# A change to a kernel

A Trainium2 kernel in raw Bass. Each change is traced through the code before it is run; then its result is given, and at the end why.

## The inputs

From the reference program:

~~~python
kernel_name = 'mk_macaron_d1_jaxref_r8_60652c'
_drawn_inputs = setup_inputs
def setup_inputs(seed: int=0):
    np.random.seed(seed)
    _w = jnp.asarray
    def _L0_attn_setup():
        import jax, jax.numpy as jnp
        import numpy as np
        B, S, D = (4, 256, 128)
        key = jax.random.key(seed)
        k1, k2, k3, k4 = jax.random.split(key, 4)
        x = jax.random.normal(k1, (B, S, D), dtype=jnp.float32)
        Qw = jax.random.normal(k2, (D, D), dtype=jnp.float32) / 40
        Kw = jax.random.normal(k3, (D, D), dtype=jnp.float32) / 40
        Vw = jax.random.normal(k4, (D, D), dtype=jnp.float32) / 40
        return {'x': x, 'Qw': Qw, 'Kw': Kw, 'Vw': Vw}
    _L0_attn_in = _L0_attn_setup()
    def _L0_ffn_setup():
        import jax, jax.numpy as jnp
        import numpy as np
        B, S, D, H, E = (2, 256, 128, 512, 8)
        key = jax.random.key(seed)
        k0, k1, k2, k3 = jax.random.split(key, 4)
        x = jax.random.normal(k0, (B, S, D), dtype=jnp.float32)
        router_w = jax.random.normal(k1, (E, D), dtype=jnp.float32) * 0.02
        w1 = jax.random.normal(k2, (E, D, H), dtype=jnp.float32) * 0.02
        w2 = jax.random.normal(k3, (E, H, D), dtype=jnp.float32) * 0.02
        return {'x': x, 'router_w': router_w, 'w1': w1, 'w2': w2}
    _L0_ffn_in = _L0_ffn_setup()
    _d = {'L0_attn_x': _L0_attn_in['x'], 'L0_attn_Qw': _L0_attn_in['Qw'], 'L0_attn_Kw': _L0_attn_in['Kw'], 'L0_attn_Vw': _L0_attn_in['Vw'], 'L0_ffn_router_w': _L0_ffn_in['router_w'], 'L0_ffn_w1': _L0_ffn_in['w1'], 'L0_ffn_w2': _L0_ffn_in['w2']}
    _x0 = _d['L0_attn_x']
    _d['L0_attn_x'] = jax.random.normal(jax.random.fold_in(jax.random.key(seed), 1), (4, 512, 128), dtype=_x0.dtype)
    del _x0
    return _d
def setup_inputs(seed=0):
    import zlib
    import numpy as np
    out = dict(_drawn_inputs(seed))
    spreads = {}
    factors = {'L0_attn_Qw': 8.0, 'L0_attn_Kw': 8.0}
    for name, (base, spread) in spreads.items():
        noise = np.random.default_rng([zlib.crc32(name.encode()), seed]).standard_normal(out[name].shape)
        drawn = base * np.exp(spread * noise) if base else spread * noise
        out[name] = jnp.asarray(drawn.astype(out[name].dtype))
    for name, factor in factors.items():
        out[name] = (out[name] * factor).astype(out[name].dtype)
    return out
~~~

## The kernel

This version passes the check below. Parts that the changes do not touch are left out, as marked.

~~~python
from contextlib import ExitStack
from itertools import chain
import concourse.bass as bass
from concourse import mybir
F32 = mybir.dt.float32
BF16 = mybir.dt.bfloat16
I32 = mybir.dt.int32
ALU = mybir.AluOpType
ACT = mybir.ActivationFunctionType
AX = mybir.AxisListType.X
P = 128
D = 128
H = 512
E = 8
TOP = 2
BATCH, SEQ = 4, 512
TILES = BATCH * SEQ // P
GROUPS = 2
GT = TILES // GROUPS
HALF = GT // 2
HC = H // P
MAX_BLOCKS = (GT * P * TOP + (P - 1) * E) // P
LAG = 2
UNROLL = 4
HEAD = LAG + UNROLL + (MAX_BLOCKS - LAG - UNROLL) % UNROLL
MIDDLE = LAG + (MAX_BLOCKS - LAG) % UNROLL
LONG_HEAD = HEAD + 2 * UNROLL
BLOCKS = GROUPS * MAX_BLOCKS
LN_EPS = 1e-5
TOPK_EPS = 1e-9
SCORE_SCALE = float(D) ** -0.5
MASKED = -3.0e38
RSQRT_MAGIC = float(0x5F3759DF)
NEWTON_STEPS = 3
def macaron(nc, x, q_w, k_w, v_w, router_w, w1, w2, out):
    with ExitStack() as ctx:
        def sb(name, shape, dt=F32):
            return ctx.enter_context(nc.sbuf_tensor(name, shape, dt))
        def sem(name):
            return ctx.enter_context(nc.semaphore(name))
        slots_in = [nc.dram_tensor(f"slots_in{g}", (MAX_BLOCKS * P, D), F32).ap() for g in range(GROUPS)]
        slots_out = [nc.dram_tensor(f"slots_out{g}", (MAX_BLOCKS * P, D), F32).ap() for g in range(GROUPS)]
        ROWS = TOP * GT * P
        final_rows = nc.dram_tensor("final_rows", (ROWS + MAX_BLOCKS * P, D), F32).ap()
        row_table = nc.dram_tensor("row_table", (P * MAX_BLOCKS, 1), I32).ap()
        w1_sb, w2_sb = sb("w1_sb", [P, E * H]), sb("w2_sb", [P, E * H])
        qw, kw, vw = sb("qw", [P, D]), sb("kw", [P, D]), sb("vw", [P, D])
        router_rows, router_T = sb("router_rows", [E, D]), sb("router_T", [P, E])
        ident, ident16 = sb("ident", [P, P]), sb("ident16", [P, P], BF16)
        before16 = sb("before16", [P, P], BF16)
        ones16 = sb("ones16", [P, P], BF16)
        causal16 = sb("causal16", [P, P], BF16)
        rev_e = sb("rev_e", [P, E])
        block_floor = sb("block_floor", [P, E, GT])
        block_no = sb("block_no", [1, MAX_BLOCKS, E - 1])
        zeros = sb("zeros", [P, MAX_BLOCKS * D])
        token_row = sb("token_row", [P, TOP, GT], I32)
        spare_row = sb("spare_row", [P, MAX_BLOCKS], I32)
        xs = sb("xs", [P, TILES, D])
        xn = [sb(f"xn{g}", [P, GT, D]) for g in range(GROUPS)]
        stats = [sb(f"stats{g}", [P, GT, 6]) for g in range(GROUPS)]
        moments = sb("moments", [P, TILES, 2])
        var_eps, rstd, newton = sb("var_eps", [P, TILES]), sb("rstd", [P, TILES]), sb("newton", [P, TILES])
        half_bits = sb("half_bits", [P, TILES], I32)
        nT = [sb(f"nT{g}", [P, 2, HALF * P]) for g in range(GROUPS)]
        logit, shifted, expd = sb("logit", [P, GT, E]), sb("shifted", [P, GT, E]), sb("expd", [P, GT, E])
# ... lines 67 to 70 left out
        prob1, prob2, den = sb("prob1", [P, GT]), sb("prob2", [P, GT]), sb("den", [P, GT])
        gate = [sb(f"gate{g}", [P, TOP, GT]) for g in range(GROUPS)]
        over = sb("over", [P, E, GT])
        n_blocks, last_block, first_block = sb("n_blocks", [P, E]), sb("last_block", [P, E]), sb("first_block", [P, E])
        slot = sb("slot", [P, GT, E])
        slot_f = sb("slot_f", [P, TOP, GT])
        slot_of = [sb(f"slot_of{g}", [P, TOP, GT], I32) for g in range(GROUPS)]
        slot_in_block, block_of = sb("slot_in_block", [P, TOP, GT], I32), sb("block_of", [P, TOP, GT], I32)
        table_at = sb("table_at", [P, TOP, GT], I32)
        row_of = sb("row_of", [P, MAX_BLOCKS], I32)
        past = sb("past", [1, MAX_BLOCKS, E - 1])
        expert_f = sb("expert_f", [1, MAX_BLOCKS])
        expert_at = sb("expert_at", [1, BLOCKS], I32)
        xb = [sb(f"xb{k}", [P, D]) for k in range(UNROLL)]
        xT = [sb(f"xT{k}", [P, P]) for k in range(2)]
        w1_block = [sb(f"w1_block{k}", [P, H]) for k in range(2)]
        act = [sb(f"act{k}", [P, H]) for k in range(2)]
        yb = [sb(f"yb{k}", [P, D]) for k in range(UNROLL)]
        y_rows = [sb(f"y_rows{g}", [P, GT, TOP, D]) for g in range(GROUPS)]
        QT, KT = [sb(f"QT{h}", [P, SEQ]) for h in range(2)], [sb(f"KT{h}", [P, SEQ]) for h in range(2)]
        V = [sb(f"V{h}", [P, HALF, D]) for h in range(2)]
# ... lines 92 to 95 left out
        bank = [ctx.enter_context(nc.psum_tensor(f"bank{k}", [P, 512], F32)) for k in range(8)]
# ... lines 97 to 104 left out
        consts, zeros_set, slots_zeroed = sem("consts"), sem("zeros_set"), [sem(f"slots_zeroed{g}") for g in range(GROUPS)]
        router_T_ps, router_T_sb = sem("router_T_ps"), sem("router_T_sb")
        dve_step = sem("dve_step")
        normed, nT_written, nT_copied = sem("normed"), sem("nT_written"), sem("nT_copied")
        logits_ready = sem("logits_ready")
        shifted_ready, expd_ready = sem("shifted_ready"), sem("expd_ready")
        picked_ready, ranked = sem("picked_ready"), sem("ranked")
        slotted, routed = sem("slotted"), sem("routed")
        table_spare, table_placed, table_written = sem("table_spare"), sem("table_placed"), sem("table_written")
        table_loaded = sem("table_loaded")
        final_stored = [sem(f"final_stored{k}") for k in range(UNROLL)]
        final_loaded = [sem(f"final_loaded{q}") for q in range(GT // 2)]
        scattered = [sem(f"scattered{g}") for g in range(GROUPS)]
        gathered = [[sem(f"gathered{g}_{t}") for t in range(GT)] for g in range(GROUPS)]
        x_loaded = [sem(f"x_loaded{k}") for k in range(UNROLL)]
        y_stored = [sem(f"y_stored{k}") for k in range(UNROLL)]
        xT_ready, xT_copied = sem("xT_ready"), sem("xT_copied")
        w1_copied = sem("w1_copied")
        h_ready, act_ready = sem("h_ready"), sem("act_ready")
        y_ready, y_copied = sem("y_ready"), sem("y_copied")
        def pair(name):
            return [sem(f"{name}{h}") for h in range(2)]
# ... lines 127 to 134 left out
        NORM_OF_ROUTE = [0, 1, 3, 5]
        NORM_OF_ATTEND = [2, 4]
        def nT_ps(n, h):
            return bank[6] if n == NORM_OF_ROUTE[3] else bank[h]
        def group_of_norm(n):
            return NORM_OF_ROUTE.index(n) % GROUPS if n in NORM_OF_ROUTE else NORM_OF_ATTEND.index(n)
        TRANSPOSES_BESIDE = 3
        LOGITS_BESIDE = 5
        RANKS_BESIDE = 8
        FIRST_COMBINE = MAX_BLOCKS + LAG + UNROLL
        FIRST_RANKS_BESIDE = 3
        ALONE = 0
        def nth(c, i):
            return c + UNROLL * i
        def uses(c, i):
            return c // UNROLL + 1 + i
        def run_steps(eng, m, step, table=None, head=HEAD, middle=MIDDLE, beside=None, at_switch=None):
            base = m * BLOCKS
            def steps(first, n, i):
                more = []
                if table:
                    regs, lag = table
                    b0, b1 = max(first - lag, 0), min(first + n - lag, BLOCKS)
                    offsets = regs[:max(b1 - b0, 0)]
                    if offsets:
                        eng.load(offsets, expert_at[0:1, bass.ds(b0 + UNROLL * i, b1 - b0)])
                    more = [{b: eng.snap(reg, min_val=0, max_val=(E - 1) * H)
                             for b, reg in zip(range(b0, b1), offsets)}]
                for s in range(first, first + n):
                    last = s - BLOCKS if first >= BLOCKS else -1
                    step([L for L in range(LAG + 1) if last < L <= s], base + s, s, i, *more)
                    if beside and i is ALONE:
                        beside(s)
            def alone(first, end):
                for s in range(first, end, UNROLL):
                    steps(s, min(UNROLL, end - s), ALONE)
            def loop(first, end):
                if first < end:
                    with eng.Fori(0, (end - first) // UNROLL) as i:
                        steps(first, UNROLL, i)
            alone(0, head)
            loop(head, MAX_BLOCKS)
            if at_switch:
                at_switch()
            alone(MAX_BLOCKS, MAX_BLOCKS + middle)
            loop(MAX_BLOCKS + middle, BLOCKS)
            alone(BLOCKS, BLOCKS + LAG)
        @block.sync
        def _(sp):
            x_tiles = x.rearrange("b (t p) d -> p (b t) d", p=P)
            for g in range(GROUPS):
                for h in range(2):
                    t0 = g * GT + h * HALF
                    sp.dma_start(xs[:, t0:t0 + HALF, :], x_tiles[:, t0:t0 + HALF, :]).then_inc(x_in[g][h], 16)
                if g == 0:
                    sp.dma_start(router_rows[:], router_w).then_inc(router_in, 16)
            for e in range(0, E, 2):
                sp.dma_start(w1_sb[:, e * H:(e + 2) * H].rearrange("d (e h) -> d e h", h=H),
                             w1[e:e + 2].rearrange("e d h -> d e h")).then_inc(w1_in, 16)
            for e in range(0, E, 2):
                sp.dma_start(w2_sb[:, e * H:(e + 2) * H].rearrange("p (e c d) -> p e c d", c=HC, d=D),
                             w2[e:e + 2].rearrange("e (c p) d -> p e c d", p=P)).then_inc(w2_in, 16)
            for dst, src in ((qw, q_w), (kw, k_w), (vw, v_w)):
                sp.dma_start(dst[:], src).then_inc(attn_w_in, 16)
            def load(g, b, c, i):
                k = c % UNROLL
                if c >= UNROLL:
                    sp.wait_ge(xT_ready, nth(c, i) - UNROLL + 1)
                sp.dma_start(xb[k][:], slots_in[g][bass.ds(b * P, P), :]).then_inc(x_loaded[k], 16)
            def store(g, b, c, i):
                k = c % UNROLL
                sp.wait_ge(y_copied, nth(c, i) + 1)
                sp.dma_start(slots_out[g][bass.ds(b * P, P), :], yb[k][:]).then_inc(y_stored[k], 16)
            def expert_phase(m):
                base = m * BLOCKS
                def step(s, i):
                    for b, move in ((s + UNROLL, load), (s - LAG, store)):
                        if move is store and m == 1 and b >= MAX_BLOCKS:
                            continue
                        if 0 <= b < BLOCKS:
                            g = b // MAX_BLOCKS
                            move(g, b - g * MAX_BLOCKS + UNROLL * i, base + b, i)
                def steps(first, end):
                    for s in range(first, end):
                        step(s, ALONE)
                def loop(first, end):
                    with sp.Fori(0, (end - first) // UNROLL) as i:
                        for j in range(UNROLL):
                            step(first + j, i)
                sp.wait_ge(scattered[0], 16 * TOP * GT * (m + 1))
                for b in range(UNROLL):
                    load(0, b, base + b, ALONE)
                steps(0, HEAD)
                loop(HEAD, MAX_BLOCKS - UNROLL)
                sp.wait_ge(scattered[1], 16 * TOP * GT * (m + 1))
                steps(MAX_BLOCKS - UNROLL, MAX_BLOCKS + MIDDLE)
                loop(MAX_BLOCKS + MIDDLE, BLOCKS - UNROLL)
                steps(BLOCKS - UNROLL, BLOCKS + LAG)
            expert_phase(0)
            expert_phase(1)
            o_tiles = out.rearrange("b (t p) d -> p (b t) d", p=P)
            for k in range(UNROLL):
                stored = len([b for b in range(MAX_BLOCKS) if b % UNROLL == k])
                sp.wait_ge(final_stored[k], 16 * stored)
            final_tiles = final_rows[0:ROWS, :].rearrange("(k t p) d -> p t k d", p=P, k=TOP)
            for q in range(GT // 2):
                t = slice(2 * q, 2 * q + 2)
                for k in range(TOP):
                    sp.dma_start(y_rows[1][:, t, k, :], final_tiles[:, t, k, :]).then_inc(final_loaded[q], 16)
            for t in range(0, TILES, 2):
                sp.wait_ge(combined, TILES + t + 2)
                sp.dma_start(o_tiles[:, t:t + 2, :], xs[:, t:t + 2, :]).then_inc(out_stored, 16)
            sp.wait_ge(out_stored, 16 * TILES // 2)
        @block.gpsimd
        def _(pool):
            pool.memset(zeros[:], 0.0).then_inc(zeros_set, 1)
            pool.memset(ident[:], 0.0).then_inc(consts, 1)
            pool.memset(ident16[:], 0.0).then_inc(consts, 1)
            pool.memset(before16[:], 1.0).then_inc(consts, 1)
            pool.memset(ones16[:], 1.0).then_inc(consts, 1)
            pool.memset(causal16[:], 0.0).then_inc(consts, 1)
            pool.wait_ge(consts, 5)
            for m in (ident, ident16):
                pool.affine_select(out=m[:], in_=m[:], compare_op=ALU.not_equal, fill=1.0, base=0,
                                   pattern=[[-1, P]], channel_multiplier=1).then_inc(consts, 1)
            pool.affine_select(out=before16[:], in_=before16[:], compare_op=ALU.is_gt, fill=0.0, base=0,
                               pattern=[[1, P]], channel_multiplier=-1).then_inc(consts, 1)
            pool.affine_select(out=causal16[:], in_=causal16[:], compare_op=ALU.is_ge, fill=MASKED, base=0,
                               pattern=[[-1, P]], channel_multiplier=1).then_inc(consts, 1)
            pool.iota(rev_e[:], [[-1, E]], base=E, channel_multiplier=0,
                      allow_small_or_imprecise_dtypes=True).then_inc(consts, 1)
            pool.iota(block_floor[:], [[0, E], [P, GT]], base=0, channel_multiplier=0,
                      allow_small_or_imprecise_dtypes=True).then_inc(consts, 1)
            pool.iota(block_no[:], [[1, MAX_BLOCKS], [0, E - 1]], base=0, channel_multiplier=0,
                      allow_small_or_imprecise_dtypes=True).then_inc(consts, 1)
            pool.iota(token_row[:], [[GT * P, TOP], [P, GT]], base=0, channel_multiplier=1).then_inc(consts, 1)
            pool.iota(spare_row[:], [[P, MAX_BLOCKS]], base=ROWS, channel_multiplier=1).then_inc(consts, 1)
            pool.wait_ge(zeros_set, 1)
            for g in range(GROUPS):
                pool.dma_start(slots_in[g].rearrange("(p n) d -> p (n d)", p=P), zeros[:]).then_inc(slots_zeroed[g], 16)
            def scatter(r):
                g = r % GROUPS
                if r < GROUPS:
                    pool.wait_ge(slots_zeroed[g], 16)
                pool.wait_ge(slotted, r + 1)
                for t in range(GT):
                    for k in range(TOP):
                        pool.indirect_dma_start(
                            slots_in[g], bass.IndirectOffsetOnAxis(ap=slot_of[g][:, k, t:t + 1], axis=0),
                            xn[g][:, t, :], None).then_inc(scattered[g], 16)
            def gather(p):
                g = p % GROUPS
                for k in range(UNROLL):
                    done = len([G for G in range((p + 1) * MAX_BLOCKS) if G % UNROLL == k])
                    pool.wait_ge(y_stored[k], 16 * done)
                for t in range(GT):
                    for k in range(TOP):
                        pool.indirect_dma_start(
                            y_rows[g][:, t, k, :], None, slots_out[g],
                            bass.IndirectOffsetOnAxis(ap=slot_of[g][:, k, t:t + 1], axis=0)
                        ).then_inc(gathered[g][t], 16)
                        yield
            def write_row_table():
                pool.wait_ge(table_spare, 16)
                pool.wait_ge(table_placed, 1)
                for t in range(GT):
                    for k in range(TOP):
                        pool.indirect_dma_start(
                            row_table, bass.IndirectOffsetOnAxis(ap=table_at[:, k, t:t + 1], axis=0),
                            token_row[:, k, t:t + 1], None).then_inc(table_written, 16)
                pool.wait_ge(table_written, 16 * TOP * GT)
                pool.dma_start(row_of[:], row_table.rearrange("(p b) o -> p (b o)", p=P)).then_inc(table_loaded, 16)
                pool.wait_ge(table_loaded, 16)
            def store_final(b):
                G = BLOCKS + MAX_BLOCKS + b
                pool.wait_ge(y_copied, G + 1)
                pool.indirect_dma_start(
                    final_rows, bass.IndirectOffsetOnAxis(ap=row_of[:, b:b + 1], axis=0),
                    yb[G % UNROLL][:], None).then_inc(final_stored[b % UNROLL], 16)
            scatter(0)
            scatter(1)
            for p in range(GROUPS):
                for _ in gather(p):
                    pass
            scatter(2)
            pool.dma_start(row_table.rearrange("(p b) o -> p (b o)", p=P), spare_row[:]).then_inc(table_spare, 16)
            scatter(3)
            write_row_table()
            returning = gather(2)
            for b in range(MAX_BLOCKS):
                store_final(b)
                if b > 0:
                    next(returning, None)
        @block.scalar
        def _(sc):
            def copy_nT(n, h):
                g, idx = group_of_norm(n), 2 * n + h
                sc.wait_ge(nT_written, idx + 1)
                nc.scalar.copy(nT[g][:, h, :], nT_ps(n, h)[:]).then_inc(nT_copied, 1)
            def exp_logits(r):
                sc.wait_ge(shifted_ready, r + 1)
                nc.scalar.activation(expd[:], shifted[:], ACT.Exp).then_inc(expd_ready, 1)
            offset_regs = [sc.alloc_register(f"offset_act{n}") for n in range(UNROLL)]
            def expert_step(stages, c, s, i, offset):
                if 0 in stages:
                    G, k = nth(c, i), c % 2
                    if c >= 2:
                        sc.wait_ge(h_ready, G - 1)
                    nc.scalar.copy(w1_block[k][:], w1_sb[:, bass.ds(offset[s], H)]).then_inc(w1_copied, 1)
                if 1 in stages:
                    G, k = nth(c - 1, i), (c - 1) % 2
# ... lines 346 to 349 left out
            def expert_phase(m, **beside):
                sc.wait_ge(routed, GROUPS * m + 1)
                run_steps(sc, m, expert_step, table=(offset_regs, 0),
                          at_switch=lambda: sc.wait_ge(routed, GROUPS * (m + 1)), **beside)
            def project(a):
                for h in range(2):
                    sc.wait_ge(q_written[h], a + 1)
                    nc.scalar.copy(QT[h][:], q_ps[h][:]).then_inc(q_copied[h], 1)
                    sc.wait_ge(v_written[h], a + 1)
                    nc.scalar.copy(V[h][:].rearrange("p t d -> p (t d)"), v_ps[:]).then_inc(v_copied[h], 1)
            def attend(a):
                def soften(i, h):
                    n, t, w = HALF * a + i, GT * a + HALF * h + i, (i + 1) * P
                    sc.wait_ge(bias_ready[h], n + 1)
                    if n >= 2:
                        sc.wait_ge(pT_written[h], n - 1)
                    nc.scalar.activation(probs[h][n % 2][:, 0:w], s_ps[h][n % 2][:, 0:w], ACT.Exp,
                                         bias=exp_bias[:, t:t + 1], scale=SCORE_SCALE,
                                         accum_out=row_sum[:, t:t + 1]).then_inc(exped[h], 1)
                def copy_pT(i, h):
                    n, w = HALF * a + i, (i + 1) * P
                    sc.wait_ge(pT_written[h], n + 1)
                    if n:
                        sc.wait_ge(o_written[h], n)
                    nc.scalar.copy(probs_T[h][:, 0:w], pT_ps[h][:, 0:w]).then_inc(pT_copied[h], 1)
                units = [(i, h) for i in range(HALF) for h in range(2)]
                soften(*units[0])
                soften(*units[1])
                for u in range(GT):
                    if u + 2 < GT:
                        soften(*units[u + 2])
                    copy_pT(*units[u])
            def copy_both(n):
                copy_nT(n, 0)
                copy_nT(n, 1)
            sc.wait_ge(router_T_ps, 1)
            nc.scalar.copy(router_T[:], router_ps[:, 0:E]).then_inc(router_T_sb, 1)
            copy_both(NORM_OF_ROUTE[0])
            exp_logits(0)
# ... lines 389 to 399 left out
            attend(1)
            def route_last(s):
                if s == TRANSPOSES_BESIDE:
                    copy_nT(NORM_OF_ROUTE[3], 0)
                if s == TRANSPOSES_BESIDE + 1:
                    copy_nT(NORM_OF_ROUTE[3], 1)
                if s == LOGITS_BESIDE:
                    exp_logits(3)
            expert_phase(1, head=LONG_HEAD, beside=route_last)
        @block.vector
        def _(dve):
            v = nc.vector
            steps = [0]
            counts = [0]
            def then(ins):
                ins.then_inc(dve_step, 1)
                steps[0] += 1
                dve.wait_ge(dve_step, steps[0])
                return ins
            def tile_stats(t):
                v.bn_stats(stats[t // GT][:, t % GT, :], xs[:, t, :]).then_inc(counted, 1)
                counts[0] += 1
            ln_work = var_eps, half_bits, rstd, newton
            def normalise(*norms):
                dve.wait_ge(counted, counts[0])
                tiles = [(n, t) for n in norms for t in range(GT)]
                for j, (n, t) in enumerate(tiles):
                    last = v.bn_aggr(moments[:, j, :], stats[group_of_norm(n)][:, t, :])
                then(last)
                var_eps, half_bits, rstd, newton = (a[:, 0:len(tiles)] for a in ln_work)
                then(v.tensor_scalar(var_eps, moments[:, 0:len(tiles), 1], LN_EPS, None, ALU.add))
                then(v.tensor_scalar(half_bits, var_eps.bitcast(I32), 1, None, ALU.logical_shift_right))
                then(v.tensor_scalar(rstd.bitcast(I32), half_bits, -1.0, RSQRT_MAGIC, ALU.mult, ALU.add))
                yield
                for k in range(NEWTON_STEPS):
                    if k == 2:
                        yield
                    then(v.tensor_tensor(newton, rstd, rstd, ALU.mult))
                    then(v.scalar_tensor_tensor(newton, newton, -0.5, var_eps, ALU.mult, ALU.mult))
                    then(v.scalar_tensor_tensor(rstd, newton, 1.5, rstd, ALU.add, ALU.mult))
                for j, (n, t) in enumerate(tiles):
                    if j and j % HALF == 0:
                        yield
                    g = group_of_norm(n)
                    v.tensor_scalar(xn[g][:, t, :], xs[:, g * GT + t, :], moments[:, j, 0:1], rstd[:, j:j + 1],
                                    ALU.subtract, ALU.mult).then_inc(normed, 1)
                dve.wait_ge(normed, (norms[-1] + 1) * GT)
                yield
            def per_tile(a):
                return a[:].unsqueeze(2).to_broadcast([P, GT, E])
# ... lines 450 to 454 left out
            def route(r):
                g = r % GROUPS
                dve.wait_ge(logits_ready, r + 1)
                then(v.tensor_copy(logit[:], logit_ps.rearrange("p (t e) -> p t e", e=E)))
                then(v.tensor_reduce(top[:], logit[:], AX, ALU.max))
                v.tensor_tensor(shifted[:], logit[:], per_tile(top), ALU.subtract).then_inc(shifted_ready, 1)
                yield
                pick_top(logit, pick1)
                dve.wait_ge(shifted_ready, r + 1)
                yield
                then(v.scalar_tensor_tensor(logit2[:], pick1[:], MASKED, logit[:], ALU.mult, ALU.add))
                then(v.tensor_reduce(top[:], logit2[:], AX, ALU.max))
                pick_top(logit2, pick2)
                v.tensor_tensor(picked16[:], pick1[:], pick2[:], ALU.add).then_inc(picked_ready, 1)
                yield
                dve.wait_ge(ranked, r + 1)
                then(v.tensor_tensor(over[:], count_ps.unsqueeze(2).to_broadcast([P, E, GT]),
                                     block_floor[:], ALU.is_gt))
                then(v.tensor_reduce(n_blocks[:], over[:], AX, ALU.add))
                then(v.tensor_tensor_scan(last_block[:], n_blocks[:], n_blocks[:], 0.0, ALU.add, ALU.bypass))
                then(v.tensor_tensor(first_block[:], last_block[:], n_blocks[:], ALU.subtract))
                then(v.scalar_tensor_tensor(
                    slot[:], first_block[:].unsqueeze(1).to_broadcast([P, GT, E]), float(P),
                    rank_ps.rearrange("p (t e) -> p t e", e=E), ALU.mult, ALU.add))
                yield
                for k, chosen in enumerate((pick1, pick2)):
                    then(v.tensor_tensor(work[:], slot[:], chosen[:], ALU.mult))
                    then(v.tensor_reduce(slot_f[:, k, :], work[:], AX, ALU.add))
                v.tensor_copy(slot_of[g][:], slot_f[:]).then_inc(slotted, 1)
                if r == 3:
                    dve.wait_ge(slotted, r + 1)
                    v.tensor_scalar(slot_in_block[:], slot_of[g][:], P - 1, None, ALU.bitwise_and)
                    then(v.tensor_scalar(block_of[:], slot_of[g][:], P.bit_length() - 1, None,
                                         ALU.logical_shift_right))
                    v.scalar_tensor_tensor(table_at[:], slot_in_block[:], float(MAX_BLOCKS), block_of[:],
                                           ALU.mult, ALU.add).then_inc(table_placed, 1)
                yield
                then(v.tensor_tensor(past[:], block_no[:],
                                     last_block[0:1, 0:E - 1].unsqueeze(1).to_broadcast([1, MAX_BLOCKS, E - 1]),
                                     ALU.is_ge))
                then(v.tensor_reduce(expert_f[:], past[:], AX, ALU.add))
                v.tensor_scalar(expert_at[:, g * MAX_BLOCKS:(g + 1) * MAX_BLOCKS], expert_f[:], float(H), None, ALU.mult).then_inc(routed, 1)
                dve.wait_ge(routed, r + 1)
                yield
            def gates(r):
                g = r % GROUPS
                dve.wait_ge(expd_ready, r + 1)
                then(v.tensor_reduce(den[:], expd[:], AX, ALU.add))
                then(v.reciprocal(prob1[:], den[:]))
                then(v.tensor_tensor(work[:], expd[:], pick2[:], ALU.mult))
                then(v.tensor_reduce(prob2[:], work[:], AX, ALU.add))
                yield
                then(v.tensor_tensor(prob2[:], prob2[:], prob1[:], ALU.mult))
                then(v.scalar_tensor_tensor(den[:], prob1[:], TOPK_EPS, prob2[:], ALU.add, ALU.add))
                then(v.reciprocal(den[:], den[:]))
                then(v.scalar_tensor_tensor(gate[g][:, 0, :], prob1[:], 0.5, den[:], ALU.mult, ALU.mult))
                then(v.scalar_tensor_tensor(gate[g][:, 1, :], prob2[:], 0.5, den[:], ALU.mult, ALU.mult))
                yield
            def beside(pieces):
                return lambda s: next(pieces, None)
            def rest(pieces):
                for _ in pieces:
                    pass
            def expert_step(stages, c, s, i):
                m = c // BLOCKS if s < BLOCKS else (c - LAG) // BLOCKS
                if 0 in stages:
                    G, k = nth(c, i), c % 2
                    dve.wait_ge(xT_ready, G + 1)
                    if c >= 2:
                        dve.wait_ge(h_ready, G - 1)
                    v.tensor_copy(xT[k][:], xT_ps[k][:, 0:P]).then_inc(xT_copied, 1)
                if 2 in stages:
                    c2 = c - 2
                    G, k = nth(c2, i), c2 % UNROLL
                    dve.wait_ge(y_ready, G + 1)
                    b = s - LAG - MAX_BLOCKS
                    if m == 1 and b >= UNROLL:
                        dve.wait_ge(final_stored[b % UNROLL], 16 * (b // UNROLL + i))
                    elif c2 >= UNROLL:
                        dve.wait_ge(y_stored[k], 16 * (uses(c2, i) - 1))
                    v.tensor_copy(yb[k][:], y_ps[c2 % 2][:, 0:D]).then_inc(y_copied, 1)
            def combine(p, t):
                g = p % GROUPS
                tile = xs[:, g * GT + t, :]
                if p == 3:
                    dve.wait_ge(final_loaded[t // 2], 16 * TOP)
                else:
                    dve.wait_ge(gathered[g][t], 16 * TOP * (p // GROUPS + 1))
                then(v.scalar_tensor_tensor(tile, y_rows[g][:, t, 0, :], gate[g][:, 0, t:t + 1], tile,
                                            ALU.mult, ALU.add))
                v.scalar_tensor_tensor(tile, y_rows[g][:, t, 1, :], gate[g][:, 1, t:t + 1], tile,
                                       ALU.mult, ALU.add).then_inc(combined, 1)
            def combine_and_count(p, t):
                combine(p, t)
                dve.wait_ge(combined, p * GT + t + 1)
                tile_stats(p * GT + t)
            def copy_keys(a):
                for h in range(2):
                    dve.wait_ge(k_written[h], a + 1)
                    v.tensor_copy(KT[h][:], k_ps[h][:]).then_inc(k_copied[h], 1)
            def attend(a, beside):
                def maxima(i, h):
                    n, t, w = HALF * a + i, GT * a + HALF * h + i, (i + 1) * P
                    dve.wait_ge(scored[h], n + 1)
                    then(v.reduce_max(neg_max[:, t:t + 1], s_ps[h][n % 2][:, 0:w], AX, negate=True))
                    v.tensor_scalar(exp_bias[:, t:t + 1], neg_max[:, t:t + 1], SCORE_SCALE, None,
                                    ALU.mult).then_inc(bias_ready[h], 1)
                def finish(i, h):
                    n, t = HALF * a + i, GT * a + HALF * h + i
                    dve.wait_ge(exped[h], n + 1)
                    then(v.reciprocal(row_inv[:, t:t + 1], row_sum[:, t:t + 1]))
                    dve.wait_ge(o_written[h], n + 1)
                    v.scalar_tensor_tensor(xs[:, t, :], o_ps[h][:, 0:D], row_inv[:, t:t + 1],
                                           xs[:, t, :], ALU.mult, ALU.add).then_inc(attended[h], 1)
                    beside(2 * i + h)
                    dve.wait_ge(attended[h], n + 1)
                    tile_stats(t)
                units = [(i, h) for i in range(HALF) for h in range(2)]
                for u in range(3):
                    maxima(*units[u])
                for u in range(GT):
                    if u + 3 < GT:
                        maxima(*units[u + 3])
                    finish(*units[u])
            dve.wait_ge(consts, 14)
            for t in range(GT):
                if t % HALF == 0:
                    dve.wait_ge(x_in[0][t // HALF], 16)
                tile_stats(t)
            rest(normalise(NORM_OF_ROUTE[0]))
            rest(route(0))
            rest(gates(0))
            for t in range(GT):
                if t % HALF == 0:
                    dve.wait_ge(x_in[1][t // HALF], 16)
                tile_stats(GT + t)
            rest(normalise(NORM_OF_ROUTE[1]))
            pieces = chain(route(1), gates(1))
            def beside_first(s):
                if s < MAX_BLOCKS:
                    next(pieces, None)
                elif s == MAX_BLOCKS:
                    rest(pieces)
                    dve.wait_ge(scattered[0], 16 * TOP * GT)
                elif 0 <= s - FIRST_COMBINE < GT:
                    combine_and_count(0, s - FIRST_COMBINE)
                elif s >= FIRST_COMBINE + GT:
                    next(norm_pieces, None)
# ... lines 603 to 607 left out
            for t in range(HALF, GT):
                combine_and_count(1, t)
            dve.wait_ge(scattered[1], 16 * TOP * GT)
            rest(normalise(NORM_OF_ROUTE[2], NORM_OF_ATTEND[1]))
            rest(route(2))
            copy_keys(1)
            attend(1, beside(gates(2)))
            pieces = chain(normalise(NORM_OF_ROUTE[3]), iter([None]),
                           route(3), gates(3))
            run_steps(dve, 1, expert_step, head=LONG_HEAD, middle=MIDDLE + UNROLL, beside=beside(pieces))
            for p in (2, 3):
                for t in range(GT):
                    combine(p, t)
        @block.tensor
        def _(pe):
            offset_regs = [pe.alloc_register(f"offset_pe{n}") for n in range(UNROLL)]
            def transpose_normed(n, h):
# ... lines 625 to 633 left out
            def transpose_both(n):
                transpose_normed(n, 0)
                transpose_normed(n, 1)
# ... lines 637 to 657 left out
            def expert_phase(m, **beside):
                def step(stages, c, s, i, offset):
                    if 0 in stages:
                        G, k = nth(c, i), c % 2
                        pe.wait_ge(x_loaded[c % UNROLL], 16 * uses(c, i))
                        if c >= 2:
                            pe.wait_ge(xT_copied, G - 1)
                        nc.tensor.transpose(xT_ps[k][:, 0:P], xb[c % UNROLL][:], ident[:]).then_inc(xT_ready, 1)
                    if 1 in stages:
                        c1 = c - 1
                        G, k = nth(c1, i), c1 % 2
                        pe.wait_ge(xT_copied, G + 1)
                        pe.wait_ge(w1_copied, G + 1)
                        if c1 >= 2:
                            pe.wait_ge(act_ready, G - 1)
                        for q in range(HC):
                            mm = nc.tensor.matmul(h_ps[k][:, q * P:(q + 1) * P], w1_block[k][:, q * P:(q + 1) * P],
                                                  xT[k][:], start=True, stop=True)
                        mm.then_inc(h_ready, 1)
                    if 2 in stages:
                        c2 = c - 2
                        G, k = nth(c2, i), c2 % 2
                        at = offset[s - 2]
                        pe.wait_ge(act_ready, G + 1)
                        if c2 >= 2:
                            pe.wait_ge(y_copied, G - 1)
                        for q in range(HC):
                            mm = nc.tensor.matmul(y_ps[k][:, 0:D], act[k][:, q * P:(q + 1) * P],
                                                  w2_sb[:, bass.ds(at + q * D, D)], start=(q == 0), stop=(q == HC - 1))
                        mm.then_inc(y_ready, 1)
                pe.wait_ge(routed, GROUPS * m + 1)
                run_steps(pe, m, step, table=(offset_regs, LAG),
                          at_switch=lambda: pe.wait_ge(routed, GROUPS * (m + 1)), **beside)
            def project(a, h):
                pe.wait_ge(nT_copied, 2 * NORM_OF_ATTEND[a] + h + 1)
                x_T = nT[a][:, h, :]
                nc.tensor.matmul(q_ps[h][:], qw[:], x_T, start=True, stop=True).then_inc(q_written[h], 1)
                nc.tensor.matmul(k_ps[h][:], kw[:], x_T, start=True, stop=True).then_inc(k_written[h], 1)
                if h:
                    pe.wait_ge(v_copied[0], a + 1)
# ... lines 698 to 701 left out
            def attend(a):
                def score(i, h):
                    n, w = HALF * a + i, (i + 1) * P
                    if i >= 2:
                        pe.wait_ge(exped[h], n - 1)
                    bank_s = s_ps[h][n % 2]
                    nc.tensor.matmul(bank_s[:, 0:w], QT[h][:, i * P:w], KT[h][:, 0:w], start=True, stop=True,
                                     skip_group_check=True)
                    nc.tensor.matmul(bank_s[:, i * P:w], ident16[:], causal16[:], start=False, stop=True,
                                     skip_group_check=True).then_inc(scored[h], 1)
                def transpose_probs(i, h):
                    n = HALF * a + i
                    pe.wait_ge(exped[h], n + 1)
                    if i:
                        pe.wait_ge(pT_copied[h], n)
                    for j in range(i + 1):
                        mm = nc.tensor.transpose(pT_ps[h][:, j * P:(j + 1) * P],
                                                 probs[h][n % 2][:, j * P:(j + 1) * P], ident[:])
                    mm.then_inc(pT_written[h], 1)
                def mix(i, h):
                    n = HALF * a + i
                    pe.wait_ge(pT_copied[h], n + 1)
                    if i:
                        pe.wait_ge(attended[h], n)
                    for j in range(i + 1):
                        mm = nc.tensor.matmul(o_ps[h][:, 0:D], probs_T[h][:, j * P:(j + 1) * P], V[h][:, j, :],
                                              start=(j == 0), stop=(j == i))
                    mm.then_inc(o_written[h], 1)
                for h in range(2):
                    pe.wait_ge(q_copied[h], a + 1)
                    pe.wait_ge(k_copied[h], a + 1)
                pe.wait_ge(v_copied[1], a + 1)
                units = [(i, h) for i in range(HALF) for h in range(2)]
                for u in range(3):
                    score(*units[u])
                transpose_probs(*units[0])
                for u in range(GT):
                    if u + 3 < GT:
                        score(*units[u + 3])
                    if u + 1 < GT:
                        transpose_probs(*units[u + 1])
                    mix(*units[u])
            pe.wait_ge(consts, 14)
            pe.wait_ge(router_in, 16)
            nc.tensor.transpose(router_ps[:, 0:E], router_rows[:], ident[0:E, 0:E]).then_inc(router_T_ps, 1)
# ... lines 747 to 753 left out
            expert_phase(0, beside=lambda s: ranks(1) if s == FIRST_RANKS_BESIDE else None)
            pe.wait_ge(y_copied, BLOCKS)
            pe.wait_ge(attn_w_in, 48)
            transpose_both(NORM_OF_ATTEND[0])
# ... lines 758 to 782 left out
_INS = ['L0_attn_x', 'L0_attn_Qw', 'L0_attn_Kw', 'L0_attn_Vw', 'L0_ffn_router_w', 'L0_ffn_w1', 'L0_ffn_w2']
def kernel(**inputs):
# ... lines 785 to 790 left out
    for name in _INS:
        a = _np.ascontiguousarray(inputs[name])
        arrays[f"in_{name}"] = a
        args.append(nc.dram_tensor(f"in_{name}", a.shape, _mybir.dt.from_np(a.dtype), kind="ExternalInput").ap())
    out = nc.dram_tensor("out", inputs['L0_attn_x'].shape, _mybir.dt.float32, kind="ExternalOutput").ap()
# ... lines 796 to 799 left out
~~~

## The check

Each version is built for the chip and then run in the instruction-level simulator with its race detector on. The run must end, and the outputs must be finite and agree with the reference within bounds. A version can fail by a data race, a semaphore race, a deadlock, NaN or inf, wrong values, a read of memory that it has not written, or a refusal by the build. The simulator fills memory that was never written with NaN and refuses most reads of bytes that still belong to an earlier tile. The race detector takes semaphore waits and drains, with what follows from them, as order. Queue order serves between TensorE's matmuls and transposes, except in the row-tile case below; on another engine it does not order a compute instruction's write after an earlier compute instruction's read, whatever the distance. It also counts as data races, when nothing orders them, two engines on one PSUM bank and 32-partition quadrant, reads included; two matmuls from different row tiles of one tiling mode into one bank and quadrant; and two Pool instructions in which different Q7 cores both read or both write the same 16 partitions, the cores being counted from each operand's start partition. A wait on an engine's compute instruction covers its earlier compute instructions. Most reads of SBUF or PSUM bytes last written under another tensor's name are refused, padding included.

## Change 1, to the kernel above

~~~diff
--- before.py
+++ after.py
@@ -42,7 +42,7 @@
         slots_out = [nc.dram_tensor(f"slots_out{g}", (MAX_BLOCKS * P, D), F32).ap() for g in range(GROUPS)]
         ROWS = TOP * GT * P
         final_rows = nc.dram_tensor("final_rows", (ROWS + MAX_BLOCKS * P, D), F32).ap()
-        row_table = nc.dram_tensor("row_table", (P * MAX_BLOCKS, 1), I32).ap()
+        numbered_slots = nc.dram_tensor("numbered_slots", (MAX_BLOCKS * P, D + 1), F32).ap()
         w1_sb, w2_sb = sb("w1_sb", [P, E * H]), sb("w2_sb", [P, E * H])
         qw, kw, vw = sb("qw", [P, D]), sb("kw", [P, D]), sb("vw", [P, D])
         router_rows, router_T = sb("router_rows", [E, D]), sb("router_T", [P, E])
@@ -54,10 +54,10 @@
         block_floor = sb("block_floor", [P, E, GT])
         block_no = sb("block_no", [1, MAX_BLOCKS, E - 1])
         zeros = sb("zeros", [P, MAX_BLOCKS * D])
-        token_row = sb("token_row", [P, TOP, GT], I32)
-        spare_row = sb("spare_row", [P, MAX_BLOCKS], I32)
+        numbered = sb("numbered", [P, MAX_BLOCKS, D + 1])
         xs = sb("xs", [P, TILES, D])
-        xn = [sb(f"xn{g}", [P, GT, D]) for g in range(GROUPS)]
+        xn_numbered = [sb(f"xn_numbered{k}", [P, GT, D + 1]) for k in range(TOP)]
+        xn = [sb("xn0", [P, GT, D]), xn_numbered[0][:, :, 0:D]]
         stats = [sb(f"stats{g}", [P, GT, 6]) for g in range(GROUPS)]
         moments = sb("moments", [P, TILES, 2])
         var_eps, rstd, newton = sb("var_eps", [P, TILES]), sb("rstd", [P, TILES]), sb("newton", [P, TILES])
@@ -75,13 +75,12 @@
         slot = sb("slot", [P, GT, E])
         slot_f = sb("slot_f", [P, TOP, GT])
         slot_of = [sb(f"slot_of{g}", [P, TOP, GT], I32) for g in range(GROUPS)]
-        slot_in_block, block_of = sb("slot_in_block", [P, TOP, GT], I32), sb("block_of", [P, TOP, GT], I32)
-        table_at = sb("table_at", [P, TOP, GT], I32)
-        row_of = sb("row_of", [P, MAX_BLOCKS], I32)
         past = sb("past", [1, MAX_BLOCKS, E - 1])
         expert_f = sb("expert_f", [1, MAX_BLOCKS])
         expert_at = sb("expert_at", [1, BLOCKS], I32)
-        xb = [sb(f"xb{k}", [P, D]) for k in range(UNROLL)]
+        xb_numbered = [sb(f"xb_numbered{k}", [P, D + 1]) for k in range(UNROLL)]
+        xb = [a[:, 0:D] for a in xb_numbered]
+        row_of = [sb(f"row_of{k}", [P, 1], I32) for k in range(UNROLL)]
         xT = [sb(f"xT{k}", [P, P]) for k in range(2)]
         w1_block = [sb(f"w1_block{k}", [P, H]) for k in range(2)]
         act = [sb(f"act{k}", [P, H]) for k in range(2)]
@@ -110,8 +109,8 @@
         shifted_ready, expd_ready = sem("shifted_ready"), sem("expd_ready")
         picked_ready, ranked = sem("picked_ready"), sem("ranked")
         slotted, routed = sem("slotted"), sem("routed")
-        table_spare, table_placed, table_written = sem("table_spare"), sem("table_placed"), sem("table_written")
-        table_loaded = sem("table_loaded")
+        numbered_set, slots_numbered = sem("numbered_set"), sem("slots_numbered")
+        second_copied, row_known = sem("second_copied"), sem("row_known")
         final_stored = [sem(f"final_stored{k}") for k in range(UNROLL)]
         final_loaded = [sem(f"final_loaded{q}") for q in range(GT // 2)]
         scattered = [sem(f"scattered{g}") for g in range(GROUPS)]
@@ -143,6 +142,7 @@
         RANKS_BESIDE = 8
         FIRST_COMBINE = MAX_BLOCKS + LAG + UNROLL
         FIRST_RANKS_BESIDE = 3
+        LAST_GROUP = 2 * BLOCKS - MAX_BLOCKS
         ALONE = 0
         def nth(c, i):
             return c + UNROLL * i
@@ -198,9 +198,13 @@
                 sp.dma_start(dst[:], src).then_inc(attn_w_in, 16)
             def load(g, b, c, i):
                 k = c % UNROLL
-                if c >= UNROLL:
+                last = c >= LAST_GROUP
+                if c >= LAST_GROUP + UNROLL:
+                    sp.wait_ge(row_known, c - LAST_GROUP + UNROLL * i - UNROLL + 1)
+                elif c >= UNROLL:
                     sp.wait_ge(xT_ready, nth(c, i) - UNROLL + 1)
-                sp.dma_start(xb[k][:], slots_in[g][bass.ds(b * P, P), :]).then_inc(x_loaded[k], 16)
+                here, source = (xb_numbered[k], numbered_slots) if last else (xb[k], slots_in[g])
+                sp.dma_start(here[:], source[bass.ds(b * P, P), :]).then_inc(x_loaded[k], 16)
             def store(g, b, c, i):
                 k = c % UNROLL
                 sp.wait_ge(y_copied, nth(c, i) + 1)
@@ -267,11 +271,16 @@
                       allow_small_or_imprecise_dtypes=True).then_inc(consts, 1)
             pool.iota(block_no[:], [[1, MAX_BLOCKS], [0, E - 1]], base=0, channel_multiplier=0,
                       allow_small_or_imprecise_dtypes=True).then_inc(consts, 1)
-            pool.iota(token_row[:], [[GT * P, TOP], [P, GT]], base=0, channel_multiplier=1).then_inc(consts, 1)
-            pool.iota(spare_row[:], [[P, MAX_BLOCKS]], base=ROWS, channel_multiplier=1).then_inc(consts, 1)
+            for k in range(TOP):
+                pool.iota(xn_numbered[k][:, :, D], [[P, GT]], base=k * GT * P, channel_multiplier=1,
+                          allow_small_or_imprecise_dtypes=True).then_inc(consts, 1)
             pool.wait_ge(zeros_set, 1)
             for g in range(GROUPS):
                 pool.dma_start(slots_in[g].rearrange("(p n) d -> p (n d)", p=P), zeros[:]).then_inc(slots_zeroed[g], 16)
+            pool.memset(numbered[:], 0.0).then_inc(numbered_set, 1)
+            pool.wait_ge(numbered_set, 1)
+            pool.iota(numbered[:, :, D], [[1, MAX_BLOCKS]], base=ROWS, channel_multiplier=MAX_BLOCKS,
+                      allow_small_or_imprecise_dtypes=True).then_inc(numbered_set, 1)
             def scatter(r):
                 g = r % GROUPS
                 if r < GROUPS:
@@ -279,9 +288,12 @@
                 pool.wait_ge(slotted, r + 1)
                 for t in range(GT):
                     for k in range(TOP):
+                        here, rows = slots_in[g], xn[g][:, t, :]
+                        if r == 3:
+                            here, rows = numbered_slots, xn_numbered[k][:, t, :]
                         pool.indirect_dma_start(
-                            slots_in[g], bass.IndirectOffsetOnAxis(ap=slot_of[g][:, k, t:t + 1], axis=0),
-                            xn[g][:, t, :], None).then_inc(scattered[g], 16)
+                            here, bass.IndirectOffsetOnAxis(ap=slot_of[g][:, k, t:t + 1], axis=0),
+                            rows, None).then_inc(scattered[g], 16)
             def gather(p):
                 g = p % GROUPS
                 for k in range(UNROLL):
@@ -294,32 +306,24 @@
                             bass.IndirectOffsetOnAxis(ap=slot_of[g][:, k, t:t + 1], axis=0)
                         ).then_inc(gathered[g][t], 16)
                         yield
-            def write_row_table():
-                pool.wait_ge(table_spare, 16)
-                pool.wait_ge(table_placed, 1)
-                for t in range(GT):
-                    for k in range(TOP):
-                        pool.indirect_dma_start(
-                            row_table, bass.IndirectOffsetOnAxis(ap=table_at[:, k, t:t + 1], axis=0),
-                            token_row[:, k, t:t + 1], None).then_inc(table_written, 16)
-                pool.wait_ge(table_written, 16 * TOP * GT)
-                pool.dma_start(row_of[:], row_table.rearrange("(p b) o -> p (b o)", p=P)).then_inc(table_loaded, 16)
-                pool.wait_ge(table_loaded, 16)
             def store_final(b):
                 G = BLOCKS + MAX_BLOCKS + b
+                pool.wait_ge(row_known, b + 1)
                 pool.wait_ge(y_copied, G + 1)
                 pool.indirect_dma_start(
-                    final_rows, bass.IndirectOffsetOnAxis(ap=row_of[:, b:b + 1], axis=0),
+                    final_rows, bass.IndirectOffsetOnAxis(ap=row_of[G % UNROLL][:], axis=0),
                     yb[G % UNROLL][:], None).then_inc(final_stored[b % UNROLL], 16)
             scatter(0)
+            pool.wait_ge(numbered_set, 2)
+            pool.dma_start(numbered_slots.rearrange("(p n) d -> p n d", p=P), numbered[:]).then_inc(slots_numbered, 16)
             scatter(1)
             for p in range(GROUPS):
                 for _ in gather(p):
                     pass
             scatter(2)
-            pool.dma_start(row_table.rearrange("(p b) o -> p (b o)", p=P), spare_row[:]).then_inc(table_spare, 16)
+            pool.wait_ge(slots_numbered, 16)
+            pool.wait_ge(second_copied, GT // 2)
             scatter(3)
-            write_row_table()
             returning = gather(2)
             for b in range(MAX_BLOCKS):
                 store_final(b)
@@ -403,9 +407,13 @@
                     copy_nT(NORM_OF_ROUTE[3], 0)
                 if s == TRANSPOSES_BESIDE + 1:
                     copy_nT(NORM_OF_ROUTE[3], 1)
-                if s == LOGITS_BESIDE:
-                    exp_logits(3)
+                q = s - TRANSPOSES_BESIDE - 2
+                if 0 <= q < GT // 2:
+                    pair_of_tiles = slice(2 * q, 2 * q + 2)
+                    nc.scalar.copy(xn_numbered[1][:, pair_of_tiles, 0:D],
+                                   xn[1][:, pair_of_tiles, :]).then_inc(second_copied, 1)
             expert_phase(1, head=LONG_HEAD, beside=route_last)
+            exp_logits(3)
         @block.vector
         def _(dve):
             v = nc.vector
@@ -481,13 +489,6 @@
                     then(v.tensor_tensor(work[:], slot[:], chosen[:], ALU.mult))
                     then(v.tensor_reduce(slot_f[:, k, :], work[:], AX, ALU.add))
                 v.tensor_copy(slot_of[g][:], slot_f[:]).then_inc(slotted, 1)
-                if r == 3:
-                    dve.wait_ge(slotted, r + 1)
-                    v.tensor_scalar(slot_in_block[:], slot_of[g][:], P - 1, None, ALU.bitwise_and)
-                    then(v.tensor_scalar(block_of[:], slot_of[g][:], P.bit_length() - 1, None,
-                                         ALU.logical_shift_right))
-                    v.scalar_tensor_tensor(table_at[:], slot_in_block[:], float(MAX_BLOCKS), block_of[:],
-                                           ALU.mult, ALU.add).then_inc(table_placed, 1)
                 yield
                 then(v.tensor_tensor(past[:], block_no[:],
                                      last_block[0:1, 0:E - 1].unsqueeze(1).to_broadcast([1, MAX_BLOCKS, E - 1]),
@@ -523,6 +524,12 @@
                     if c >= 2:
                         dve.wait_ge(h_ready, G - 1)
                     v.tensor_copy(xT[k][:], xT_ps[k][:, 0:P]).then_inc(xT_copied, 1)
+                    b = s - MAX_BLOCKS
+                    if m == 1 and b >= 0:
+                        k = c % UNROLL
+                        if b >= UNROLL:
+                            dve.wait_ge(final_stored[b % UNROLL], 16 * (b // UNROLL + i))
+                        v.tensor_copy(row_of[k][:], xb_numbered[k][:, D:D + 1]).then_inc(row_known, 1)
                 if 2 in stages:
                     c2 = c - 2
                     G, k = nth(c2, i), c2 % UNROLL
@@ -612,9 +619,9 @@
             rest(route(2))
             copy_keys(1)
             attend(1, beside(gates(2)))
-            pieces = chain(normalise(NORM_OF_ROUTE[3]), iter([None]),
-                           route(3), gates(3))
+            pieces = chain(normalise(NORM_OF_ROUTE[3]), iter([None]), route(3))
             run_steps(dve, 1, expert_step, head=LONG_HEAD, middle=MIDDLE + UNROLL, beside=beside(pieces))
+            rest(gates(3))
             for p in (2, 3):
                 for t in range(GT):
                     combine(p, t)
~~~

### Trace

1. Hunks in the diff's order.
 - DRAM: `row_table` goes; `numbered_slots` (23·128, 129) fp32 arrives.
 - SBUF: `token_row` and `spare_row` go; `numbered` [128,23,129] and `xn_numbered[0..1]` [128,8,129] arrive; `xn[1]` becomes a view of `xn_numbered[0]`.
 - The table index tiles go; `xb_numbered[0..3]` [128,129] carry `xb`; `row_of` becomes four [128,1] I32 tiles.
 - Four semaphores go; `numbered_set`, `slots_numbered`, `second_copied`, `row_known` arrive.
 - `LAST_GROUP`; the SP `load` wait, source and destination.
 - Pool iotas, memset, `scatter(3)`, `store_final`, main order.
 - ACT: `exp_logits(3)` moves after the phase; four copies into `xn_numbered[1]`.
 - DVE: table code goes from `route`; a row copy joins stage 0; `gates(3)` moves after the phase.

2. Constants: GT=8, MAX_BLOCKS=3064//128=23, HEAD=7, MIDDLE=3, LONG_HEAD=15, BLOCKS=46, LAST_GROUP=92−23=69, ROWS=2048. `consts` counts 5 memsets, 4 selects, 3 iotas and 2 new iotas: 14, which matches `wait_ge(consts, 14)`.

3. Space. Growth is 11868 for `numbered` plus about 4.1 KiB, near 16 KiB per partition. The printed tiles come to roughly 150 KiB with a generous guess for left-out ones, far from about 208 KiB. Semaphores: four out, four in.

4. Does the numbering stay right? `numbered[:, :, D]` is 2048+23p+n; the DMA under `"(p n) d -> p n d"` puts it in row 23p+n, so each empty slot names its own spare row, up to 2048+2943=4991 of 4992 rows. `xn_numbered[k][:, :, D]` is 1024k+128t+p, which is the `"(k t p) d"` layout of `final_tiles`. All are exact in fp32 and convert exactly to I32. Normalisation and the ACT copies write only `0:D`, so the column survives.

5. Is column D ordered before the Pool DMA that reads it? The Pool never waits for `consts` 14. It does wait for `slotted` 4, incremented by DVE, which began with `dve.wait_ge(consts, 14)`; that chain orders the iotas. `numbered` is memset, waited at `numbered_set` 1, iota'd, and waited at 2 before its DMA. `slots_numbered` 16 precedes `scatter(3)`, so the scatters land over the initial image.

6. Is `xn_numbered[1]` complete for the scatter? ACT runs q=0..3 at s=5..8, all below LONG_HEAD=15 and therefore with `i is ALONE`; four increments meet `second_copied` GT//2=4. The ACT copies have no wait on `normed`. Before them, at s=4, ACT executed `copy_nT(5, 1)` with `nT_written` 12, produced by PE transposes of group 1's normalised tiles. The PE's own wait is in `transpose_normed`, left out. Those transposes read the same tiles after DVE's writes, so ACT inherits the order on what is printed. No later norm overwrites `xn[1]`.

7. SP loads of the last group. Phase 1 base is 46. After `loop(7, 19)`, three trips reaching b=22, the wait `scattered[1] >= 512` covers all of `scatter(3)`, which still increments `scattered[1]`. Then s=19..25 loads b=23..29, c=69..75. For c=69..72 the wait is `xT_ready >= c-3`: c−4 transposed, and PE was the only reader. For c=73: `row_known >= 1`; c=75: 3. Loop s=26..29 starts at c=76, value 4+4i, with four trips; the last, s=41, loads b=45, c=91, waits for 19, the number of c=87. Each reuse follows the DVE row copy, and DVE had already waited for the transpose, so both old readers of `xb_numbered[k]` are covered.

8. DVE row copies. At s=23, b=0, c=69, k=1. `dve.wait_ge(xT_ready, G + 1)` follows PE's `x_loaded` wait, so column D has landed. b=0..3 write fresh `row_of` tiles. b=4 waits `final_stored[0] >= 16`; in the loop b=7 waits `final_stored[3] >= 16(1+i)`; the last trip i=3 with b=10, actual block 22, waits `final_stored[2] >= 16·5`, blocks 2,6,10,14,18. So the indirect store that used `row_of[k]` is finished. Pool uses `G % UNROLL` with G=69+b, the same k. The name k is reassigned, but stage 2 sets its own.

9. Could two stores share one `final_stored` in flight? `store_final(b+4)` needs `row_known` b+5, after DVE saw block b stored. One at a time; a wait for a full multiple of 16 is what the Trainium skill requires of a DMA's semaphore.

10. Circular waits? DVE step 27 waits for final store 0, which needs `y_copied` 70 from step 25. Pool after store 1 enters `gather(2)`, needing SP's store of c=68 at SP step 24; that step needs `row_known` 2 (DVE step 24) and `y_copied` 69 (DVE step 24, stage 2). Neither depends on stores 2 onward. DVE step 29 then waits for store 2, issued after the gather's wait. SP at s=41 needs number 19 from DVE step 41. Pool waiting for `second_copied` stops group 1's scatter and, behind it in Pool's queue, `gather(2)` and the final stores; ACT steps 5..8 need none of these: they use group 0, already scattered. No cycle.

11. Moved gates. `route(3)` slots at s=9 and routes at s=10 (4 norm pieces, 1 empty, 6 route), so `run_steps` does not leave it unfinished before the switch. `exp_logits(3)` waits `shifted_ready` 4; `gates(2)` had finished with `expd` during `attend(1)`. DVE waits `expd_ready` 4 after its phase, and ACT's phase needs nothing from `gates(3)`. `pick2` and `shifted` are not rewritten meanwhile. The former `slotted` self-wait guarded only the removed table reads.

12. Operands. All new compute is fp32/I32 in SBUF from partition 0, partition step one full row; Pool writes no PSUM; scatter rows are 129 elements on both sides. No PSUM access is added; the readers of `shifted`, `expd` and `pick2` move later, in SBUF. Left-out users of `xn[1]` see a view rather than a handle; nothing printed objects to `[:, t, :]` on it.

13. Weighing: no fault found. The riskiest new access is the reload of `xb_numbered[k]` beside the DVE number read; `sp.wait_ge(row_known, c - LAST_GROUP + UNROLL * i - UNROLL + 1)` closes it. The remaining doubt lies with the unseen `transpose_normed`. The expectation is a pass.

Verdict before the run: it passes the check (chance of passing: 87 in 100).

### Result

The version passed the check.

## Why change 1 passed

A near version was refused by the build:

~~~text
AssertionError: indirect_dma_start: the indexed AP [[130, 2944], [1, 129]] (in_ when in_offset is given, out when out_offset is given) must be contiguous. The chip reads each indexed row at base + index * (product of the sizes after the offset axis) and ignores the AP's strides. Index a contiguous view instead, for example flatten the tensor and multiply the indices by the real row stride.
  line 803, in kernel: macaron(nc, *args, out)
  line 253, in macaron: @block.gpsimd
  line 327, in _: scatter(3)
  line 296, in scatter: pool.indirect_dma_start(
~~~

From that version to this one (the hunks that bear on the fault; 6 others are left out):

~~~diff
--- before.py
+++ after.py
@@ -41,7 +41,7 @@
         slots_in = [nc.dram_tensor(f"slots_in{g}", (MAX_BLOCKS * P, D), F32).ap() for g in range(GROUPS)]
         slots_out = [nc.dram_tensor(f"slots_out{g}", (MAX_BLOCKS * P, D), F32).ap() for g in range(GROUPS)]
-        ROWS = 1 + TOP * GT * P
+        ROWS = TOP * GT * P
         final_rows = nc.dram_tensor("final_rows", (ROWS + MAX_BLOCKS * P, D), F32).ap()
-        numbered_slots = nc.dram_tensor("numbered_slots", (MAX_BLOCKS * P, D + 2), F32).ap()
+        numbered_slots = nc.dram_tensor("numbered_slots", (MAX_BLOCKS * P, D + 1), F32).ap()
         w1_sb, w2_sb = sb("w1_sb", [P, E * H]), sb("w2_sb", [P, E * H])
         qw, kw, vw = sb("qw", [P, D]), sb("kw", [P, D]), sb("vw", [P, D])
@@ -55,8 +55,8 @@
         block_no = sb("block_no", [1, MAX_BLOCKS, E - 1])
         zeros = sb("zeros", [P, MAX_BLOCKS * D])
-        numbered = sb("numbered", [P, MAX_BLOCKS, D + 2])
+        numbered = sb("numbered", [P, MAX_BLOCKS, D + 1])
         xs = sb("xs", [P, TILES, D])
-        xn_numbered = [sb(f"xn_numbered{g}", [P, GT, D + 2]) for g in range(GROUPS)]
-        xn = [a[:, :, 1:D + 1] for a in xn_numbered]
+        xn_numbered = [sb(f"xn_numbered{k}", [P, GT, D + 1]) for k in range(TOP)]
+        xn = [sb("xn0", [P, GT, D]), xn_numbered[0][:, :, 0:D]]
         stats = [sb(f"stats{g}", [P, GT, 6]) for g in range(GROUPS)]
         moments = sb("moments", [P, TILES, 2])
@@ -273,8 +272,7 @@
             pool.iota(block_no[:], [[1, MAX_BLOCKS], [0, E - 1]], base=0, channel_multiplier=0,
                       allow_small_or_imprecise_dtypes=True).then_inc(consts, 1)
-            pool.iota(xn_numbered[1][:, :, 0], [[P, GT]], base=1, channel_multiplier=1,
-                      allow_small_or_imprecise_dtypes=True).then_inc(consts, 1)
-            pool.iota(xn_numbered[1][:, :, D + 1], [[P, GT]], base=1 + GT * P, channel_multiplier=1,
-                      allow_small_or_imprecise_dtypes=True).then_inc(consts, 1)
+            for k in range(TOP):
+                pool.iota(xn_numbered[k][:, :, D], [[P, GT]], base=k * GT * P, channel_multiplier=1,
+                          allow_small_or_imprecise_dtypes=True).then_inc(consts, 1)
             pool.wait_ge(zeros_set, 1)
             for g in range(GROUPS):
@@ -293,5 +291,5 @@
                         here, rows = slots_in[g], xn[g][:, t, :]
                         if r == 3:
-                            here, rows = numbered_slots[:, k:k + D + 1], xn_numbered[g][:, t, k:k + D + 1]
+                            here, rows = numbered_slots, xn_numbered[k][:, t, :]
                         pool.indirect_dma_start(
                             here, bass.IndirectOffsetOnAxis(ap=slot_of[g][:, k, t:t + 1], axis=0),
@@ -325,4 +323,5 @@
             scatter(2)
             pool.wait_ge(slots_numbered, 16)
+            pool.wait_ge(second_copied, GT // 2)
             scatter(3)
             returning = gather(2)
@@ -409,4 +408,9 @@
                 if s == TRANSPOSES_BESIDE + 1:
                     copy_nT(NORM_OF_ROUTE[3], 1)
+                q = s - TRANSPOSES_BESIDE - 2
+                if 0 <= q < GT // 2:
+                    pair_of_tiles = slice(2 * q, 2 * q + 2)
+                    nc.scalar.copy(xn_numbered[1][:, pair_of_tiles, 0:D],
+                                   xn[1][:, pair_of_tiles, :]).then_inc(second_copied, 1)
             expert_phase(1, head=LONG_HEAD, beside=route_last)
             exp_logits(3)
~~~

The change could most easily have broken at the indirect scatter that carries a row number beside each normalised row. The rule comes from the message: the indexed side of `indirect_dma_start` must be contiguous, because the chip reads each indexed row at base + index × the product of the sizes after the offset axis and ignores the strides.

Here `here, rows = numbered_slots, xn_numbered[k][:, t, :]` indexes the whole tensor of `(MAX_BLOCKS * P, D + 1)`: rows of 129 at stride 129, so index × 129 is the true row.

The near version declared `D + 2` columns and indexed `numbered_slots[:, k:k + D + 1]`. That is the refused `[[130, 2944], [1, 129]]`, at `scatter(3)`. By the message's rule each row would be addressed 129 elements apart instead of 130; not run, since the build refused it.

The price of contiguity is one source per choice: `xn_numbered[0]` and `xn_numbered[1]`, numbered by the iota with `base=k * GT * P`. Four ACT copies fill the second, and `pool.wait_ge(second_copied, GT // 2)` holds the scatter until they finish. The strided `xn[1]` view in `scatter(1)` is the side that is not indexed, so the rule does not reach it.

The trace in hindsight. The forecast was right. Steps 4 to 10 carry it: number layout, column order, ACT copies, reloads, row copies and waits all recount, including c=91 waiting for 19 and block 22 waiting for five stores.



The gap is step 12: "scatter rows are 129 elements on both sides" holds equally for the refused version, whose rows are also 129 wide. The destination's row stride against that width was not tested. Step 6 rested on the left-out `transpose_normed`, and step 3 on a rough total with left-out tiles; the pass settles both for the checker.

To carry over. When an indirect DMA is moved to a wider tensor, compare the indexed access pattern's row stride with the product of its sizes after the offset axis, not only the widths of the two sides.
